# A change to a kernel

A Trainium2 kernel in raw Bass. Each change is traced through the code before it is run; then its result is given, and at the end why.

## The inputs

From the reference program:

~~~python
kernel_name = 'mk_early_fusion_embed_d1_tok_img768_r4_4c2aba'
~~~

The reference program's inputs, by name, type and shape:

~~~text
x: float32 [16, 3, 112, 112]
x_txt: int32 [16, 128]
L0_tok_W: float32 [192, 768]
L0_tok_b: float32 [192]
L0_txt_color_W: float32 [4, 64]
L0_txt_shape_W: float32 [4, 64]
L0_txt_quantity_W: float32 [4, 64]
L0_txt_special_W: float32 [6, 192]
L0_attn_w_qkv: float32 [576, 192]
L0_attn_w_out: float32 [192, 192]
L0_attn_b_out: float32 [192]
L0_ffn_w1: float32 [192, 96]
L0_ffn_b1: float32 [96]
L0_ffn_w2: float32 [96, 8]
L0_ffn_b2: float32 [8]
L0_ffn_down_w: float32 [8, 192, 256]
L0_ffn_down_b: float32 [8, 256]
L0_ffn_up_w: float32 [8, 256, 192]
L0_ffn_gamma: float32 [192]
L0_ffn_beta: float32 [192]
~~~

## The kernel

This version passes the check below. Parts that the changes do not touch are left out, as marked.

~~~python
from contextlib import ExitStack
import numpy as np
import concourse.bass as bass
# ... lines 4 to 9 stand in the diff
AX_X = mybir.AxisListType.X
B = 16
NI, NT = 49, 128
N = NI + NT
T = B * N
C = 192
CP = C // 2
H, D = 12, 16
NUM = N // 4
KP = 6
NPATCH = B * NI
VOC = 70
E, ED = 8, 256
LN_EPS = 1e-5
GATE_EPS = 1e-8
BLK = 472
NBLK = T // BLK
TT = 118
SUB = BLK // TT
TPAD = T + 16
QW = 192
REST = N - 128
PW = 64 + REST
UNITS = 3
PAIRS = H // 2
NPAIR = B * PAIRS
PER = 2 * PAIRS
NIT = NPAIR // PER
GROUPS = PAIRS // 2
T0W = 128 + PW + 128
# ... lines 40 to 48 stand in the diff
def pair_steps(first, last):
    return range(-2 if first else 0, PER + (DRAIN if last else 0))
def looped(eng, body):
    body(0, True, False)
    with eng.Fori(1, NIT - 1, 1) as it:
        body(it, False, False)
# ... lines 55 to 108 stand in the diff
        q_st, k_st, o = [None] * 2, [None] * 2, 0
        for u in range(2):
            q_st[u], o = carve(area_a, o, [128, H, QW], BF16)
            k_st[u], o = carve(area_a, o, [128, H, N], BF16)
        part, o = [None] * 2, 0
        rest = [None] * 2
# ... lines 115 to 128 stand in the diff
        n_mv = sb("n_mv", [TT, NTILE, 2])
        n_var = sb("n_var", [TT, NTILE])
        n_rstd = sb("n_rstd", [TT, NTILE])
        hn_b = [sb(f"hn_b{u}", [CP, 2, QW]) for u in range(2)]
# ... lines 133 to 152 stand in the diff
        expl = sb("expl", [TT, NTILE, E])
        kept = sb("kept", [TT, NTILE, E])
        sum_k = sb("sum_k", [TT, NTILE])
        sum_e = sb("sum_e", [TT, NTILE])
        gate = sb("gate", [TT, NTILE, E])
        gate_b = sb("gate_b", [TT, SUB, E])
        stats = sb("stats", [TT, SUB, 6])
# ... lines 160 to 166 stand in the diff
        onehot_done, embed_mm, embed_img, embed_txt = (sem(n) for n in
            ("onehot_done", "embed_mm", "embed_img", "embed_txt"))
        h_tp, n_stat, n_mv_done, n_var_done, n_rstd_done, xn_done, xn_tp, hn_done, h2_out, h2b_done = (
            sem(n) for n in ("h_tp", "n_stat", "n_mv_done", "n_var_done", "n_rstd_done", "xn_done", "xn_tp",
                             "hn_done", "h2_out", "h2b_done"))
        qk_mm, part_a, rest_a, part_b, part_c, pad_stored = (sem(n) for n in
            ("qk_mm", "part_a", "rest_a", "part_b", "part_c", "pad_stored"))
        parts_stored = [sem(f"parts_stored{u}") for u in range(2)]
        hnb_in = [sem(f"hnb_in{u}") for u in range(2)]
        stack_in = [sem(f"stack_in{u}") for u in range(2)]
        s_mm_b, s_mm, max_b, max_done, exp1_b, exp1_a, rsum_done, att_done, tr_mm, exp2_done, pv_mm = (sem(n) for n in
            ("s_mm_b", "s_mm", "max_b", "max_done", "exp1_b", "exp1_a", "rsum_done", "att_done", "tr_mm", "exp2_done", "pv_mm"))
        v_mm, v_out, o_out, sum2_tp, rsum2_done, rep_done, rsum2_tp, onorm_done, proj_mm, h_added = (sem(n) for n in
            ("v_mm", "v_out", "o_out", "sum2_tp", "rsum2_done", "rep_done", "rsum2_tp", "onorm_done", "proj_mm", "h_added"))
        g1_mm, g1_done, logit_mm, logit_done, route_dve, route_exp = (sem(n) for n in
            ("g1_mm", "g1_done", "logit_mm", "logit_done", "route_dve", "route_exp"))
        down_mm, z_done, up_mm, acc_done = (sem(n) for n in
            ("down_mm", "z_done", "up_mm", "acc_done"))
# ... lines 185 to 252 stand in the diff
            sp.dma_start(out_v[:, 0:SUB, :], y_out[:]).then_inc(y_stored, 16)
            with sp.Fori(1, NBLK, 1) as i:
                sp.wait_ge(y_done, i + 1)
                sp.dma_start(out_v[:, bass.ds(i * SUB, SUB), :], y_out[:]).then_inc(y_stored, 16)
            sp.wait_ge(y_stored, 16 * NBLK)
# ... lines 258 to 263 stand in the diff
                    for k in range(KP):
# ... lines 265 to 314 stand in the diff
                def scores(k):
                    h, u = 2 * (k % PAIRS), k // PAIRS % 2
                    if k % PAIRS == 0:
                        pe.wait_ge(stack_in[u], it * 256 + 256 * (k // PAIRS // 2 + 1))
                    wait(pe, exp1_b, PER * it + k)
                    for e in range(2):
                        last = mm(bank[2][64 * e:64 * e + 64, 0:N], q_st[u][:, h + e, 128:QW],
# ... lines 322 to 386 left out
                for s in pair_steps(first, last_it):
# ... lines 388 to 396 left out
                        sums_back((s - 4) // 2)
                    if s % PAIRS == 5 and live((s + 1) // PAIRS, PAIRS):
                        v_proj((s + 1) // PAIRS)
# ... lines 400 to 421 stand in the diff
                    for half in range(2):
# ... lines 423 to 432 stand in the diff
                        pe.wait_ge(acc_done, E * i + e - 1)
                    for s in range(SUB):
                        for half in range(2):
                            last = mm(bank[4 + 2 * (e % 2) + s // 2][0:TT, C * (s % 2):C * (s % 2) + C],
                                      z[e % 2][:, half, TT * s:TT * s + TT], w_up[:, 2 * e + half, :],
                                      start=(half == 0), stop=(half == 1))
                    last.then_inc(up_mm, 1)
# ... lines 440 to 447 left out
        @block.scalar
        def _(act):
            fn = nc.scalar.activation
# ... lines 451 to 481 stand in the diff
                        act.wait_ge(rest_a, q + 1)
                        fn(part[u][:, 3 + t, :], rest[u][:, t, :], ACT.Copy).then_inc(part_b, 1)
            def attention(it, first, last_it):
                def live(k, unit=1):
                    return (not first or k >= 0) and (not last_it or k < PER // unit)
                def exp1(k, units):
                    src = [bank[k % 2][:, 0:N], bank[k % 2][:, N:2 * N], bank[2][:, 0:N]]
                    for w in units:
                        ins = fn(e1[k % 2][:, w, :], src[w], ACT.Exp, bias=neg_max[k % 2][:, w:w + 1],
# ... lines 491 to 509 left out
                for s in pair_steps(first, last_it):
# ... lines 511 to 514 left out
                    if live(s + 2):
                        act.wait_ge(max_b, PER * it + s + 3)
# ... lines 517 to 519 left out
                    if live(s + 2):
                        act.wait_ge(max_done, PER * it + s + 3)
                        exp1(s + 2, (0, 1)).then_inc(exp1_a, 1)
# ... lines 523 to 536 stand in the diff
                        act.wait_ge(down_mm, 2 * E * i + 2 * e + half + 1)
                        if half == 0 and not (first and e < 2):
                            act.wait_ge(up_mm, E * i + e - 1)
                        fn(z[e % 2][:, half, :], bank[(2 * e + half) % 4][:, 0:BLK], ACT.Gelu,
                           bias=down_b[:, 2 * e + half:2 * e + half + 1]).then_inc(z_done, 1)
# ... lines 542 to 545 left out
        def _(dve):
# ... lines 547 to 554 left out
            dve.wait_ge(zeroed, 1)
            for u in range(2):
# ... lines 557 to 612 stand in the diff
                def maxima(k):
                    dve.wait_ge(s_mm_b, PER * it + k + 1)
                    v.tensor_reduce(neg_max[k % 2][:, 2:3], bank[2][:, 0:N], AX_X, ALU.max, negate=True)\
                        .then_inc(max_b, 1)
                    dve.wait_ge(s_mm, PER * it + k + 1)
# ... lines 618 to 657 left out
            def logits(n):
                dve.wait_ge(logit_mm, n + 1)
# ... lines 660 to 669 stand in the diff
            flat = [TT, NTILE, E * E]
            v.tensor_reduce(top[:], logit[:], AX_X, ALU.max).then_inc(fin_dve, 1)
            v.tensor_tensor(cmp_ge, of_j, of_e, ALU.is_ge).then_inc(fin_dve, 1)
            v.tensor_tensor(cmp_gt[:], of_j, of_e, ALU.is_gt).then_inc(fin_dve, 1)
            dve.wait_ge(fin_dve, 1)
            v.tensor_tensor(shifted[:], logit[:], top[:].unsqueeze(2).to_broadcast([TT, NTILE, E]),
                            ALU.subtract).then_inc(route_dve, 1)
            dve.wait_ge(fin_dve, 3)
# ... lines 678 to 701 left out
            def experts(i, first):
# ... lines 703 to 730 left out
                v.tensor_tensor(acc, acc, gamma[:].unsqueeze(1).to_broadcast([TT, SUB, C]), ALU.mult)\
                    .then_inc(fin_dve, 1)
                dve.wait_ge(fin_dve, 15 + 3 * i)
                dve.wait_ge(h2b_done, 1)
                wait(dve, y_stored, 16 * i)
                v.tensor_tensor(y_out[:], acc, h2b[:, bass.ds(i * SUB, SUB), :], ALU.add).then_inc(y_done, 1)
            experts(0, True)
            with dve.Fori(1, NBLK, 1) as i:
                experts(i, False)
# ... lines 740 to 764 stand in the diff
                    wait(pool, rsum2_tp, PER // 2 * it + j)
                    g.tensor_tensor(rsum2_rep[:].rearrange("p c j d -> p (c j) d"),
# ... lines 767 to 775 stand in the diff
            def experts(i, first):
                pool.wait_ge(mv_done, i + 1)
                g.tensor_tensor(vy[:], mv[:, :, 1], eps[:].to_broadcast([TT, SUB]), ALU.add).then_inc(vy_done, 1)
# ... lines 779 to 784 left out
def constants():
    f = np.float32
    q = np.arange(128)
    k = np.arange(N)
    def mask(rows):
        return np.where((rows % NUM)[:, None] == (k % NUM)[None, :], f(0.5), f(1.0)).astype(f)
    pos = np.arange(NT, dtype=f)[:, None]
    inv = np.exp(-(np.arange(0, C, 2, dtype=f) / f(C)) * f(np.log(10000.0))).astype(f)
    ang = (pos * inv).astype(f)
    pe = np.stack([np.sin(ang), np.cos(ang)], axis=-1).reshape(NT, C).astype(f)
    scale = np.where(np.arange(2 * C) < C, f(D) ** f(-0.5), f(1.0)).astype(f)
    e = np.arange(E)
    return {
        "iota": np.arange(VOC, dtype=f)[:, None],
        "pe": pe.T.reshape(2, CP, NT).transpose(1, 0, 2),
        "eps": np.full((TT, 1), LN_EPS, f),
        "neg_half": np.full((128, 1), -0.5, f),
        "qk_scale": scale.reshape(3, 128).T,
        "ident": np.eye(128, dtype=f),
        "mask_a": mask(q),
        "mask_b": mask(128 + q % 64),
        "mask_r": np.roll(mask(q), REST, axis=1),
        "earlier": np.broadcast_to((e[None, :] < e[:, None]).astype(f), (TT, E, E)),
    }
def kernel(**inputs):
    import concourse.bacc as bacc
    from concourse.bass_utils import run_bass_kernel_spmd
    i = {k: np.asarray(v) for k, v in inputs.items()}
    def chunks(w):
# ... lines 814 to 819 stand in the diff
        "b_tok": i["L0_tok_b"].reshape(2, CP).T,
# ... lines 821 to 835 stand in the diff
    aps = {k: nc.dram_tensor(f"in_{k}", v.shape, mybir.dt.from_np(v.dtype), kind="ExternalInput").ap()
           for k, v in arrays.items()}
# ... lines 838 to 841 left out
~~~

## The check

Each version is built for the chip and then run in the instruction-level simulator with its race detector on. The run must end, and the outputs must be finite and agree with the reference within bounds. A version can fail by a data race, a semaphore race, a deadlock, NaN or inf, wrong values, a read of memory that it has not written, or a refusal by the build. The simulator fills memory that was never written with NaN and refuses most reads of bytes that still belong to an earlier tile.

## Change 1, to the kernel above

~~~diff
--- before.py
+++ after.py
@@ -4,6 +4,7 @@
 from concourse import mybir
 F32 = mybir.dt.float32
 BF16 = mybir.dt.bfloat16
+F32R = mybir.dt.float32r
 I32 = mybir.dt.int32
 ALU = mybir.AluOpType
 ACT = mybir.ActivationFunctionType
@@ -40,9 +41,19 @@
 AT1 = 192
 AT2 = AT1 + N
 ATW = AT2 + 192
+NTILE = NBLK * SUB
+F0, F1 = 128, C - 128
+WCHUNK = 256
 DRAIN = 5
 Q_PART = [0, 0, 0, 1, 1, 1, 2, 2]
 K_PART = [0, 1, 2, 0, 1, 2, 0, 1]
+EARLY = (("ident", (128, 128)), ("w_qk", (CP, 2, 2 * C)), ("qk_scale", (128, 3)),
+         ("neg_half", (128, 1)), ("eps", (TT, 1)))
+LATE = (("mask_a", (128, N)), ("mask_r", (128, N)), ("mask_b", (128, N)), ("w_v", (CP, 2, C)),
+        ("w_o", (128, GROUPS, C)), ("b_o", (CP, 2)), ("b1", (CP, 1)), ("w2", (CP, E)),
+        ("earlier", (TT, E, E)), ("down_b", (128, 2 * E)))
+def words(shape):
+    return int(np.prod(shape[1:]))
 def wait(eng, sem, value):
     if not (isinstance(value, int) and value <= 0):
         eng.wait_ge(sem, value)
@@ -55,54 +66,55 @@
     body(NIT - 1, False, True)
 def build(nc, a, out):
     with ExitStack() as ctx:
-        def sb(name, shape, dt=F32):
-            return ctx.enter_context(nc.sbuf_tensor(name, shape, dt))
+        def sb(name, shape, dt=F32, phase=ctx):
+            return phase.enter_context(nc.sbuf_tensor(name, shape, dt))
         def sem(name):
             return ctx.enter_context(nc.semaphore(name))
         bank = [ctx.enter_context(nc.psum_tensor(f"bank{i}", [128, 512], F32)) for i in range(8)]
         parts_dram = nc.dram_tensor("qk_parts", (3, 2 * C, TPAD), BF16).ap()
         hT = sb("hT", [CP, 2, T])
-        hn = sb("hn", [CP, 2, TPAD])
-        w_tok = sb("w_tok", [128, KP, C])
         b_tok = sb("b_tok", [CP, 2])
         table = sb("table", [VOC, C])
         iota = sb("iota", [VOC, 1])
         pe_sb = sb("pe_sb", [CP, 2, NT])
-        neg_half = sb("neg_half", [128, 1])
-        eps = sb("eps", [TT, 1])
         one = sb("one", [128, 1])
-        w_qk = sb("w_qk", [CP, 2, 2 * C])
-        qk_scale = sb("qk_scale", [128, 3])
-        w_v = sb("w_v", [CP, 2, C])
-        w_o = sb("w_o", [128, GROUPS, C])
-        b_o = sb("b_o", [CP, 2])
-        ident = sb("ident", [128, 128])
-        mask_a = sb("mask_a", [128, N])
-        mask_r = sb("mask_r", [128, N])
-        mask_b = sb("mask_b", [128, N])
-        w1 = sb("w1", [CP, 2, CP])
-        b1 = sb("b1", [CP, 1])
-        w2 = sb("w2", [CP, E])
+        early = sb("early", [128, sum(words(s) for _, s in EARLY)])
+        late = sb("late", [128, sum(words(s) for _, s in LATE)])
+        w1_hi = sb("w1_hi", [128, CP], F32R)
+        w1_lo = sb("w1_lo", [128, CP], F32R)
+        w1_1 = sb("w1_1", [128, CP], F32R)
         b2 = sb("b2", [TT, E])
-        earlier = sb("earlier", [TT, E, E])
-        down_b = sb("down_b", [128, 2 * E])
         gamma = sb("gamma", [TT, C])
         beta = sb("beta", [TT, C])
         zero = sb("zero", [128, 16], BF16)
-        area_a = sb("area_a", [128, 8960])
-        area_b = sb("area_b", [128, 7168])
         area_c = sb("area_c", [128, 7264])
+        with ExitStack() as until_attention:
+            area_b, area_h, area_a, area_d = (
+                sb(name, [128, size], phase=until_attention) for name, size in
+                (("area_b", 9216), ("area_h", 2 * TPAD), ("area_a", 8960), ("area_d", 5440)))
+        wd_hi, wd_lo, wd_1 = (sb(name, [128, E * ED], F32R) for name in ("wd_hi", "wd_lo", "wd_1"))
+        w_up = sb("w_up", [128, 2 * E, C])
+        x_hi, x_lo, x1_hi, x1_lo = (sb(name, [128, T], F32R) for name in ("x_hi", "x_lo", "x1_hi", "x1_lo"))
+        area_e = sb("area_e", [128, 9216 + 2 * TPAD + 8960 + 5440 - 9216 - 4 * T])
         def carve(area, at, shape, dt=F32):
             n = int(np.prod(shape[1:]))
-            words = n if dt is not BF16 else n // 2
-            v = area[0:shape[0], at:at + words]
+            size = n if dt is not BF16 else n // 2
+            v = area[0:shape[0], at:at + size]
             if dt is not F32:
                 v = v.bitcast(dt)
             names = ["x", "y", "z"][:len(shape) - 1]
             if len(names) > 1:
                 v = v.rearrange(f"p ({' '.join(names)}) -> p {' '.join(names)}",
                                 **dict(zip(names[1:], shape[2:])))
-            return v, at + words
+            return v, at + size
+        packed = {}
+        for area, fields in ((early, EARLY), (late, LATE)):
+            o = 0
+            for name, shape in fields:
+                packed[name], o = carve(area, o, list(shape))
+        (ident, w_qk, qk_scale, neg_half, eps, mask_a, mask_r, mask_b, w_v, w_o, b_o, b1, w2, earlier,
+         down_b) = (packed[name] for name, _ in EARLY + LATE)
+        hn, o = carve(area_h, 0, [CP, 2, TPAD])
         x_patch, o = carve(area_a, 0, [128, KP, NPATCH])
         tok_i, o = carve(area_a, o, [VOC, B * NT], I32)
         onehot, o = carve(area_a, o, [VOC, B * NT])
@@ -115,14 +127,21 @@
         for u in range(2):
             part[u], o = carve(area_b, o, [128, 9, BLK], BF16)
             rest[u], o = carve(area_b, o, [128, 3, BLK])
-        w_down, o = carve(area_b, 0, [CP, 2, E * ED])
-        w_up, o = carve(area_b, o, [128, 2 * E, C])
-        NTILE = NBLK * SUB
-        h2b, o = carve(area_a, 0, [TT, NTILE, C])
-        xn, o = carve(area_c, 0, [TT, NTILE, C])
+        wd_raw, o = carve(area_c, 0, [128, E * ED])
+        wd_1_raw, o = carve(area_c, o, [128, E * ED])
+        w1_raw, o = carve(area_c, o, [128, CP])
+        w1_1_raw, o = carve(area_c, o, [128, CP])
+        h2b, o = carve(area_e, 0, [TT, NTILE, C])
+        cmp_ge, o = carve(area_e, o, [TT, NTILE, E, E])
+        cmp_gt, _ = carve(area_e, o, [TT, NTILE, E, E])
         z = [None] * 2
         for u in range(2):
-            z[u], o = carve(area_c, o, [128, 2, BLK])
+            z[u], o = carve(area_e, o, [128, 2, BLK])
+        xn, o = carve(area_c, 0, [TT, NTILE, C])
+        w_tok, _ = carve(area_c, o, [128, KP, C])
+        xd = [None] * 2
+        for u in range(2):
+            xd[u], o = carve(area_c, o, [TT, SUB, 2 * F1])
         acc, o = carve(area_c, o, [TT, SUB, C])
         y_out = sb("y_out", [TT, SUB, C])
         n_stats = sb("n_stats", [TT, NTILE, 6])
@@ -133,20 +152,21 @@
         v_lo = [sb(f"v_lo{u}", [128, H, 2 * D]) for u in range(2)]
         v_hi = [sb(f"v_hi{u}", [128, H, 2 * D]) for u in range(2)]
         neg_max = [sb(f"neg_max{u}", [128, UNITS]) for u in range(2)]
-        e1 = [sb(f"e1_{u}", [128, UNITS, N]) for u in range(2)]
+        e1, att, p_lo, p_hi, o_norm, o = [None] * 2, [None] * 2, [None] * 4, [None] * 4, [None] * 2, 0
+        for u in range(2):
+            e1[u], o = carve(area_d, o, [128, UNITS, N])
+            att[u], o = carve(area_d, o, [128, ATW])
+            o_norm[u], o = carve(area_d, o, [128, GROUPS, N])
+        for u in range(4):
+            p_lo[u], o = carve(area_d, o, [128, T0W])
+            p_hi[u], o = carve(area_d, o, [128, N])
         sum1 = [sb(f"sum1_{u}", [128, UNITS]) for u in range(2)]
         rsum1 = [sb(f"rsum1_{u}", [128, UNITS]) for u in range(2)]
-        att = [sb(f"att{u}", [128, ATW]) for u in range(2)]
-        p_lo = [sb(f"p_lo{u}", [128, T0W]) for u in range(4)]
-        p_hi = [sb(f"p_hi{u}", [128, N]) for u in range(4)]
         o_raw = [sb(f"o_raw{u}", [128, N]) for u in range(2)]
         rsum2 = sb("rsum2", [128, 2, 4])
         rsum2_rep = sb("rsum2_rep", [128, 2, 4, 2 * D])
-        o_norm = [sb(f"o_norm{u}", [128, GROUPS, N]) for u in range(2)]
         g1 = [sb(f"g1_{u}", [CP, BLK]) for u in range(2)]
         logit = sb("logit", [TT, NBLK * SUB, E])
-        cmp_ge, _ = carve(area_c, NTILE * C, [TT, NTILE, E, E])
-        cmp_gt = sb("cmp_gt", [TT, NTILE, E, E])
         top = sb("top", [TT, NTILE])
         rank = sb("rank", [TT, NTILE, E])
         shifted = sb("shifted", [TT, NTILE, E])
@@ -160,7 +180,9 @@
         mv = sb("mv", [TT, SUB, 2])
         rstd_y = sb("rstd_y", [TT, SUB])
         vy = sb("vy", [TT, SUB])
-        patch_in, text_in, const_in = sem("patch_in"), sem("text_in"), sem("const_in")
+        patch_in, text_in, early_in, late_in = (sem(n) for n in ("patch_in", "text_in", "early_in", "late_in"))
+        w_hi_done, w_lo_done = sem("w_hi_done"), sem("w_lo_done")
+        x_lo_done = sem("x_lo_done")
         expert_w_in = sem("expert_w_in")
         preset = sem("preset")
         zeroed = sem("zeroed")
@@ -185,68 +207,76 @@
         gate_cp, fin_dve, stats_seen, mv_done, vy_done, rstdy_done, y_done, y_stored = (sem(n) for n in
             ("gate_cp", "fin_dve", "stats_seen", "mv_done", "vy_done", "rstdy_done", "y_done", "y_stored"))
         block = ctx.enter_context(nc.Block())
+        TXT_BANK = (4, 5, 7)
+        NWCHUNK = E * ED // WCHUNK
         IMG_BLKS, IMG_N = 2, NPATCH // 2
         TXT_BLKS, TXT_B = 4, 4
         def batches_before(tokens):
             return -(-tokens // N)
         def blk(t, n, width=BLK):
             return t[:, :, bass.ds(n * BLK, width)]
-        CONSTS = 25
+        TEXT_DMAS = 1 + 1 + 4 * (1 + 4 + 1) + 2
+        LATE_DMAS = 4
         @block.sync
         def _(sp):
             def load(dst, src, s):
                 sp.dma_start(dst, src).then_inc(s, 16)
-            load(w_tok[:], a["w_tok"], patch_in)
+            load(tok_i, a["tokens"].partition_broadcast(VOC), text_in)
+            load(iota[:], a["iota"], text_in)
+            for i in range(4):
+                load(table[16 * i:16 * i + 16, 0:64], a["color"][i, :].partition_broadcast(16), text_in)
+                for j in range(4):
+                    load(table[16 * j + i:16 * j + 16:4, 64:128], a["shape"], text_in)
+                load(table[i:64:4, 128:C], a["quantity"][i, :].partition_broadcast(16), text_in)
+            load(table[64:VOC, :], a["special"], text_in)
+            load(pe_sb[:], a["pe"], text_in)
+            load(w_tok, a["w_tok"], patch_in)
             load(b_tok[:], a["b_tok"], patch_in)
             for k in range(KP):
                 load(x_patch[:, k, :], a["x_patch"][:, k, :], patch_in)
-            load(tok_i, a["tokens"].partition_broadcast(VOC), text_in)
-            for i in range(4):
-                load(table[16 * i:16 * i + 16, 0:64], a["color"][i, :].partition_broadcast(16), text_in)
-            for i in range(16):
-                load(table[4 * i:4 * i + 4, 64:128], a["shape"][i % 4, :].partition_broadcast(4), text_in)
-                load(table[4 * i:4 * i + 4, 128:C], a["quantity"], text_in)
-            load(table[64:VOC, :], a["special"], text_in)
-            load(iota[:], a["iota"], text_in)
-            load(pe_sb[:], a["pe"], text_in)
-            for dst, name in ((neg_half, "neg_half"), (eps, "eps"), (w_qk, "w_qk"),
-                              (qk_scale, "qk_scale"), (w_v, "w_v"), (w_o, "w_o"), (b_o, "b_o"),
-                              (ident, "ident"), (mask_a, "mask_a"), (mask_b, "mask_b"), (mask_r, "mask_r"),
-                              (w1, "w1"),
-                              (b1, "b1"), (w2, "w2"), (earlier, "earlier"), (down_b, "down_b")):
-                load(dst[:], a[name], const_in)
-            load(b2[:], a["b2"].partition_broadcast(TT), const_in)
-            load(gamma[:], a["gamma"].partition_broadcast(TT), const_in)
-            load(beta[:], a["beta"].partition_broadcast(TT), const_in)
+            load(early[:], a["early"], early_in)
+            load(late[:], a["late"], late_in)
+            load(b2[:], a["b2"].partition_broadcast(TT), late_in)
+            load(gamma[:], a["gamma"].partition_broadcast(TT), late_in)
+            load(beta[:], a["beta"].partition_broadcast(TT), late_in)
             sp.wait_ge(preset, 1)
             for t in range(9):
                 load(parts_dram[t // 3, 128 * (t % 3):128 * (t % 3) + 128, T:TPAD], zero[:], pad_stored)
+            def stacks(u, tok):
+                for s in range(8):
+                    rows = slice(16 * s, 16 * s + 16)
+                    load(q_st[u][rows], parts_dram[Q_PART[s], 0:C, bass.ds(tok, QW)]
+                         .rearrange("(h d) n -> d h n", d=D), stack_in[u])
+                    load(k_st[u][rows], parts_dram[K_PART[s], C:2 * C, bass.ds(tok, N)]
+                         .rearrange("(h d) n -> d h n", d=D), stack_in[u])
             for n in range(NBLK):
                 sp.wait_ge(part_c, 3 * n + 3)
                 for k in range(3):
                     load(parts_dram[k, :, n * BLK:(n + 1) * BLK].rearrange("(t p) n -> p t n", p=128),
                          part[n % 2][:, 3 * k:3 * k + 3, :], parts_stored[n % 2])
-            sp.wait_ge(hn_done, NBLK)
+                if n == 1:
+                    sp.wait_ge(parts_stored[0], 48)
+                if n in (1, 2):
+                    load(hn_b[n - 1][:], hn[:, :, (n - 1) * N:(n - 1) * N + QW], hnb_in[n - 1])
+                    stacks(n - 1, (n - 1) * N)
             for u in range(2):
                 sp.wait_ge(parts_stored[u], 48 * NBLK // 2)
             sp.wait_ge(pad_stored, 16 * 9)
-            sp.wait_ge(embed_txt, 2 * TXT_BLKS)
-            sp.wait_ge(embed_img, 2 * IMG_BLKS)
+            sp.wait_ge(hn_done, NBLK)
+            sp.wait_ge(xn_tp, NBLK)
+            for dst, name in ((wd_raw, "wd_0"), (wd_1_raw[0:F1], "wd_1"), (wd_1_raw[F1:], "wd_1"),
+                              (w1_raw, "w1_0"), (w1_1_raw[0:F1], "w1_1"), (w1_1_raw[F1:], "w1_1"),
+                              (w_up[:], "w_up")):
+                load(dst, a[name], expert_w_in)
             def loads(it, first, last):
                 for u in range(2):
+                    if first:
+                        continue
                     tok = it * (2 * N) + u * N
                     wait(sp, v_mm, 2 * it + u - 1)
                     wait(sp, s_mm, PER * it + PAIRS * (u - 1))
                     load(hn_b[u][:], hn[:, :, bass.ds(tok, QW)], hnb_in[u])
-                    for s in range(8):
-                        rows = slice(16 * s, 16 * s + 16)
-                        load(q_st[u][rows], parts_dram[Q_PART[s], 0:C, bass.ds(tok, QW)]
-                             .rearrange("(h d) n -> d h n", d=D), stack_in[u])
-                        load(k_st[u][rows], parts_dram[K_PART[s], C:2 * C, bass.ds(tok, N)]
-                             .rearrange("(h d) n -> d h n", d=D), stack_in[u])
-                if first:
-                    load(w_down, a["w_down"], expert_w_in)
-                    load(w_up, a["w_up"], expert_w_in)
+                    stacks(u, tok)
             looped(sp, loads)
             out_v = out.rearrange("(t p) c -> p t c", p=TT)
             sp.wait_ge(y_done, 1)
@@ -258,6 +288,14 @@
         @block.tensor
         def _(pe):
             mm, tp = nc.tensor.matmul, nc.tensor.transpose
+            for i in range(TXT_BLKS):
+                pe.wait_ge(onehot_done, i + 1)
+                for m in range(2):
+                    q = 2 * i + m
+                    if q >= 3:
+                        pe.wait_ge(embed_txt, q - 2)
+                    mm(bank[TXT_BANK[q % 3]][0:CP, 0:512], table[:, CP * m:CP * m + CP],
+                       onehot[:, 512 * i:512 * i + 512], start=True, stop=True).then_inc(embed_mm, 1)
             pe.wait_ge(patch_in, 16 * (2 + KP))
             for i in range(IMG_BLKS):
                 for m in range(2):
@@ -265,50 +303,56 @@
                         last = mm(bank[2 * i + m][0:CP, 0:IMG_N], w_tok[:, k, CP * m:CP * m + CP],
                                   x_patch[:, k, IMG_N * i:IMG_N * (i + 1)], start=(k == 0), stop=(k == KP - 1))
                     last.then_inc(embed_mm, 1)
-            pe.wait_ge(text_in, 16 * (1 + 4 + 32 + 3))
-            pe.wait_ge(onehot_done, 1)
-            for i in range(TXT_BLKS):
-                for m in range(2):
-                    q = 2 * i + m
-                    if q >= 3:
-                        pe.wait_ge(embed_txt, q - 2)
-                    mm(bank[4 + q % 3][0:CP, 0:512], table[:, CP * m:CP * m + CP],
-                       onehot[:, 512 * i:512 * i + 512], start=True, stop=True).then_inc(embed_mm, 1)
-            def norm(base, n):
-                for u in range(2):
+            def norm_in(base, n):
+                u = n % 2
+                if base:
+                    pe.wait_ge(h_added, batches_before((n + 1) * BLK))
+                else:
+                    pe.wait_ge(embed_img, 2 * IMG_BLKS)
+                    pe.wait_ge(embed_txt, 2 * TXT_BLKS)
+                if n >= 2:
+                    pe.wait_ge(hn_done, base + n - 1)
                     if base:
-                        pe.wait_ge(h_added, batches_before((n + u + 1) * BLK))
-                    else:
-                        pe.wait_ge(embed_img, 2 * IMG_BLKS)
-                        pe.wait_ge(embed_txt, 2 * TXT_BLKS)
-                    for s in range(SUB):
-                        t = SUB * (n + u) + s
-                        for c in range(2):
-                            last = tp(bank[2 * u + s // 2][0:TT, C * (s % 2) + CP * c:][:, 0:CP],
-                                      hT[:, c, TT * t:TT * t + TT], ident[0:CP, 0:CP])
-                    last.then_inc(h_tp, 1)
-                for u in range(2):
-                    pe.wait_ge(xn_done, base + n + u + 1)
-                    if base:
-                        pe.wait_ge(h2_out, n + u + 1)
-                    for s in range(SUB):
-                        for c in range(2):
-                            last = tp(bank[2 * u + c][0:CP, TT * s:TT * s + TT],
-                                      xn[:, SUB * (n + u) + s, CP * c:CP * c + CP], ident[0:TT, 0:TT])
-                    last.then_inc(xn_tp, 1)
-            pe.wait_ge(const_in, 16 * 19)
-            for n in range(0, NBLK, 2):
-                norm(0, n)
-                for u in range(2):
-                    pe.wait_ge(hn_done, n + u + 1)
+                        pe.wait_ge(x_lo_done, n - 1)
+                for s in range(SUB):
+                    t = SUB * n + s
+                    for c in range(2):
+                        last = tp(bank[2 * u + s // 2][0:TT, C * (s % 2) + CP * c:][:, 0:CP],
+                                  hT[:, c, TT * t:TT * t + TT], ident[0:CP, 0:CP])
+                last.then_inc(h_tp, 1)
+            def norm_out(base, n):
+                u = n % 2
+                pe.wait_ge(xn_done, base + n + 1)
+                if base:
+                    pe.wait_ge(h2_out, n + 1)
+                for s in range(SUB):
+                    for c in range(2):
+                        if base:
+                            src = xn[:, SUB * n + s, 0:F0] if c == 0 else xd[u][:, s, :]
+                        else:
+                            src = xn[:, SUB * n + s, CP * c:CP * c + CP]
+                        last = tp(bank[2 * u + c][0:src.shape[-1], TT * s:TT * s + TT], src, ident[0:TT, 0:TT])
+                last.then_inc(xn_tp, 1)
+            pe.wait_ge(early_in, 16)
+            norm_in(0, 0)
+            norm_in(0, 1)
+            for n in range(NBLK + 1):
+                if n < NBLK:
+                    norm_out(0, n)
+                if n >= 1:
+                    pe.wait_ge(hn_done, n)
                     for t in range(3):
-                        q = 3 * (n + u) + t
+                        q = 3 * (n - 1) + t
                         if q >= 3:
                             pe.wait_ge(rest_a, q - 2)
                         for c in range(2):
                             last = mm(bank[4 + t][:, 0:BLK], w_qk[:, c, 128 * t:128 * t + 128],
-                                      hn[:, c, (n + u) * BLK:(n + u + 1) * BLK], start=(c == 0), stop=(c == 1))
+                                      hn[:, c, (n - 1) * BLK:n * BLK], start=(c == 0), stop=(c == 1))
                         last.then_inc(qk_mm, 1)
+                if n + 2 < NBLK:
+                    norm_in(0, n + 2)
+            pe.wait_ge(late_in, 16 * LATE_DMAS)
+            pe.wait_ge(rest_a, 3 * NBLK)
             def attention(it, first, last_it):
                 def live(k, unit=1):
                     return (not first or k >= 0) and (not last_it or k < PER // unit)
@@ -400,22 +444,32 @@
                     if s % PAIRS == 3 and live((s - 9) // PAIRS, PAIRS):
                         out_proj((s - 9) // PAIRS)
             looped(pe, attention)
-            for n in range(0, NBLK, 2):
-                norm(NBLK, n)
-                for u in range(2):
-                    pe.wait_ge(hn_done, NBLK + n + u + 1)
-                    for c in range(2):
-                        last = mm(bank[4 + u][0:CP, 0:BLK], w1[:, c, :], hn[:, c, (n + u) * BLK:(n + u + 1) * BLK],
-                                  start=(c == 0), stop=(c == 1))
-                    last.then_inc(g1_mm, 1)
-                for u in range(2):
-                    pe.wait_ge(g1_done, n + u + 1)
-                    wait(pe, logit_done, n + u)
+            def split_products(dst, cols, w_hi, w_lo, w_1, tokens):
+                pairs = ((w_hi, x_hi), (w_lo, x_hi), (w_hi, x_lo), (w_1, x1_hi), (w_1, x1_lo))
+                for n, (w, x) in enumerate(pairs):
+                    last = mm(dst, w[:, cols], x[:, tokens], start=(n == 0), stop=(n == len(pairs) - 1))
+                return last
+            norm_in(NBLK, 0)
+            norm_in(NBLK, 1)
+            pe.wait_ge(w_lo_done, 2 * NWCHUNK + 2)
+            for n in range(NBLK + 2):
+                if n < NBLK:
+                    norm_out(NBLK, n)
+                if n >= 2:
+                    pe.wait_ge(g1_done, n - 1)
+                    wait(pe, logit_done, n - 2)
                     for s in range(SUB):
-                        last = mm(bank[6][0:TT, E * s:E * s + E], g1[u][:, TT * s:TT * s + TT], w2[:],
+                        last = mm(bank[6][0:TT, E * s:E * s + E], g1[n % 2][:, TT * s:TT * s + TT], w2,
                                   start=True, stop=True)
                     last.then_inc(logit_mm, 1)
-            pe.wait_ge(expert_w_in, 32)
+                if 1 <= n <= NBLK:
+                    pe.wait_ge(hn_done, NBLK + n)
+                    pe.wait_ge(x_lo_done, n)
+                    split_products(bank[4 + (n - 1) % 2][0:CP, 0:BLK], slice(0, CP), w1_hi, w1_lo, w1_1,
+                                   slice((n - 1) * BLK, n * BLK)).then_inc(g1_mm, 1)
+                if n + 2 < NBLK:
+                    norm_in(NBLK, n + 2)
+            pe.wait_ge(expert_w_in, 16 * 7)
             pe.wait_ge(logit_done, NBLK)
             def experts(i, first):
                 def down(e):
@@ -423,10 +477,9 @@
                         q = 2 * e + half
                         if not (first and q < 4):
                             pe.wait_ge(z_done, 2 * E * i + q - 3)
-                        for c in range(2):
-                            last = mm(bank[q % 4][:, 0:BLK], w_down[:, c, ED * e + 128 * half:][:, 0:128],
-                                      hn[:, c, bass.ds(i * BLK, BLK)], start=(c == 0), stop=(c == 1))
-                        last.then_inc(down_mm, 1)
+                        at = ED * e + 128 * half
+                        split_products(bank[q % 4][:, 0:BLK], slice(at, at + 128), wd_hi, wd_lo, wd_1,
+                                       bass.ds(i * BLK, BLK)).then_inc(down_mm, 1)
                 def up(e):
                     pe.wait_ge(z_done, 2 * E * i + 2 * e + 2)
                     if not (first and e < 2):
@@ -451,31 +504,28 @@
             act.wait_ge(patch_in, 16 * (2 + KP))
             for i in range(IMG_BLKS):
                 for m in range(2):
-                    act.wait_ge(embed_mm, 2 * i + m + 1)
+                    act.wait_ge(embed_mm, 2 * TXT_BLKS + 2 * i + m + 1)
                     dst = hT[:, m, i * 8 * N:(i + 1) * 8 * N].rearrange("p (b n) -> p b n", n=N)[:, :, 0:NI]
                     fn(dst, bank[2 * i + m][0:CP, 0:IMG_N].rearrange("p (b n) -> p b n", n=NI), ACT.Identity,
                        bias=b_tok[:, m:m + 1]).then_inc(embed_img, 1)
-            def norm(base, n):
-                if base:
-                    for u in range(2):
-                        act.wait_ge(n_stat, base + n + u + 1)
-                        for s in range(0, SUB, 2):
-                            ins = fn(h2b[:, SUB * (n + u) + s:SUB * (n + u) + s + 2, :],
-                                     bank[2 * u + s // 2][0:TT, 0:2 * C], ACT.Copy)
-                        ins.then_inc(h2_out, 1)
-                for u in range(2):
-                    act.wait_ge(xn_tp, base + n + u + 1)
+            def residual(n):
+                act.wait_ge(n_stat, NBLK + n + 1)
+                for s in range(0, SUB, 2):
+                    ins = fn(h2b[:, SUB * n + s:SUB * n + s + 2, :], bank[2 * (n % 2) + s // 2][0:TT, 0:2 * C], ACT.Copy)
+                ins.then_inc(h2_out, 1)
+            act.wait_ge(early_in, 16)
+            for n in range(NBLK + 1):
+                if n < NBLK:
+                    act.wait_ge(xn_tp, n + 1)
                     for c in range(2):
-                        ins = fn(hn[:, c, (n + u) * BLK:(n + u + 1) * BLK], bank[2 * u + c][0:CP, 0:BLK], ACT.Copy)
+                        ins = fn(hn[:, c, n * BLK:(n + 1) * BLK], bank[2 * (n % 2) + c][0:CP, 0:BLK], ACT.Copy)
                     ins.then_inc(hn_done, 1)
-            act.wait_ge(const_in, 16 * 19)
-            for n in range(0, NBLK, 2):
-                norm(0, n)
-                for u in range(2):
-                    if n >= 2:
-                        act.wait_ge(parts_stored[u], 24 * n)
+                if n >= 1:
+                    u = (n - 1) % 2
+                    if n >= 3:
+                        act.wait_ge(parts_stored[u], 48 * ((n - 1) // 2))
                     for t in range(3):
-                        q = 3 * (n + u) + t
+                        q = 3 * (n - 1) + t
                         act.wait_ge(qk_mm, q + 1)
                         fn(part[u][:, t, :], bank[4 + t][:, 0:BLK], ACT.Copy,
                            scale=qk_scale[:, t:t + 1]).then_inc(part_a, 1)
@@ -523,14 +573,21 @@
             looped(act, attention)
             for u in range(2):
                 act.wait_ge(hnb_in[u], 16 * B // 2)
-            for n in range(0, NBLK, 2):
-                norm(NBLK, n)
-                for u in range(2):
-                    act.wait_ge(g1_mm, n + u + 1)
-                    fn(g1[u][:], bank[4 + u][0:CP, 0:BLK], ACT.Gelu, bias=b1[:]).then_inc(g1_done, 1)
+            residual(0)
+            for n in range(NBLK + 1):
+                if n < NBLK:
+                    act.wait_ge(xn_tp, NBLK + n + 1)
+                    for c, dst in enumerate((x_hi, x1_hi)):
+                        ins = fn(dst[:, n * BLK:(n + 1) * BLK], bank[2 * (n % 2) + c][:, 0:BLK], ACT.Copy)
+                    ins.then_inc(hn_done, 1)
+                if n + 1 < NBLK:
+                    residual(n + 1)
+                if n >= 1:
+                    act.wait_ge(g1_mm, n)
+                    fn(g1[n % 2][:], bank[4 + (n - 1) % 2][0:CP, 0:BLK], ACT.Gelu, bias=b1).then_inc(g1_done, 1)
             act.wait_ge(route_dve, 1)
             fn(expl[:], shifted[:], ACT.Exp).then_inc(route_exp, 1)
-            act.wait_ge(fin_dve, 5)
+            act.wait_ge(fin_dve, 6)
             def experts(i, first):
                 for e in range(E):
                     for half in range(2):
@@ -557,56 +614,63 @@
                 for e in range(2):
                     v.memset(v_hi[u][64 * e:64 * e + REST, e::2, D:2 * D], 1.0)
             v.memset(zero[:], 0.0).then_inc(preset, 1)
-            dve.wait_ge(text_in, 16 * (1 + 4 + 32 + 3))
-            v.tensor_scalar(onehot, tok_i, float(VOC - 1), iota[:, 0:1], ALU.min, ALU.is_equal)\
-                .then_inc(onehot_done, 1)
+            dve.wait_ge(text_in, 16 * TEXT_DMAS)
+            for i in range(TXT_BLKS):
+                cols = slice(512 * i, 512 * i + 512)
+                v.tensor_scalar(onehot[:, cols], tok_i[:, cols], float(VOC - 1), iota[:, 0:1], ALU.min, ALU.is_equal)\
+                    .then_inc(onehot_done, 1)
             for i in range(TXT_BLKS):
                 for m in range(2):
                     q = 2 * i + m
-                    dve.wait_ge(embed_mm, 2 * IMG_BLKS + q + 1)
+                    dve.wait_ge(embed_mm, q + 1)
                     dst = hT[:, m, i * TXT_B * N:(i + 1) * TXT_B * N].rearrange("p (b n) -> p b n", n=N)[:, :, NI:N]
                     v.scalar_tensor_tensor(
-                        out=dst, in0=bank[4 + q % 3][0:CP, :].rearrange("p (b n) -> p b n", n=NT),
+                        out=dst, in0=bank[TXT_BANK[q % 3]][0:CP, :].rearrange("p (b n) -> p b n", n=NT),
                         scalar=float(C) ** 0.5, in1=pe_sb[:, m, :].unsqueeze(1).to_broadcast([CP, TXT_B, NT]),
                         op0=ALU.mult, op1=ALU.add).then_inc(embed_txt, 1)
-            def norm(base, n):
-                for u in range(2):
-                    k = base + n + u + 1
-                    t0 = SUB * (n + u)
-                    dve.wait_ge(h_tp, k)
-                    for s in range(SUB):
-                        ins = v.bn_stats(n_stats[:, t0 + s, :],
-                                         bank[2 * u + s // 2][0:TT, C * (s % 2):C * (s % 2) + C])
-                    ins.then_inc(n_stat, 1)
-                    dve.wait_ge(n_stat, k)
-                    for s in range(SUB):
-                        ins = v.bn_aggr(n_mv[:, t0 + s, :], n_stats[:, t0 + s, :])
-                    ins.then_inc(n_mv_done, 1)
-                for u in range(2):
-                    k = base + n + u + 1
-                    dve.wait_ge(n_rstd_done, k)
+            def statistics(base, n):
+                k, t0 = base + n + 1, SUB * n
+                dve.wait_ge(h_tp, k)
+                for s in range(SUB):
+                    ins = v.bn_stats(n_stats[:, t0 + s, :],
+                                     bank[2 * (n % 2) + s // 2][0:TT, C * (s % 2):C * (s % 2) + C])
+                ins.then_inc(n_stat, 1)
+                dve.wait_ge(n_stat, k)
+                for s in range(SUB):
+                    ins = v.bn_aggr(n_mv[:, t0 + s, :], n_stats[:, t0 + s, :])
+                ins.then_inc(n_mv_done, 1)
+            def normalised(base, n):
+                dve.wait_ge(n_rstd_done, base + n + 1)
+                if base:
+                    dve.wait_ge(h2_out, n + 1)
+                    wait(dve, xn_tp, base + n - 1 if n >= 2 else 0)
+                for s in range(SUB):
+                    t = SUB * n + s
+                    src = bank[2 * (n % 2) + s // 2][0:TT, C * (s % 2):C * (s % 2) + C]
                     if base:
-                        dve.wait_ge(h2_out, n + u + 1)
-                    for s in range(SUB):
-                        t = SUB * (n + u) + s
-                        ins = v.tensor_scalar(xn[:, t, :], bank[2 * u + s // 2][0:TT, C * (s % 2):C * (s % 2) + C],
-                                              n_mv[:, t, 0:1], n_rstd[:, t:t + 1], ALU.subtract, ALU.mult)
-                    ins.then_inc(xn_done, 1)
-            dve.wait_ge(const_in, 16 * 19)
-            dve.wait_ge(embed_img, 2 * IMG_BLKS)
-            dve.wait_ge(embed_txt, 2 * TXT_BLKS)
-            def split(n):
-                for t in range(3):
-                    dve.wait_ge(part_a, 3 * n + t + 1)
-                    if n >= 2 and t == 0:
-                        dve.wait_ge(part_c, 3 * (n - 1))
-                    v.scalar_tensor_tensor(
-                        out=rest[n % 2][:, t, :], in0=bank[4 + t][:, 0:BLK], scalar=qk_scale[:, t:t + 1],
-                        in1=part[n % 2][:, t, :], op0=ALU.mult, op1=ALU.subtract).then_inc(rest_a, 1)
-            for n in range(0, NBLK, 2):
-                norm(0, n)
-                split(n)
-                split(n + 1)
+                        v.tensor_scalar(xd[n % 2][:, s, :].rearrange("p (r f) -> p r f", r=2),
+                                        src[:, F0:C].unsqueeze(1).to_broadcast([TT, 2, F1]),
+                                        n_mv[:, t, 0:1], n_rstd[:, t:t + 1], ALU.subtract, ALU.mult)
+                    ins = v.tensor_scalar(xn[:, t, :], src, n_mv[:, t, 0:1], n_rstd[:, t:t + 1],
+                                          ALU.subtract, ALU.mult)
+                ins.then_inc(xn_done, 1)
+            dve.wait_ge(early_in, 16)
+            statistics(0, 0)
+            for n in range(NBLK + 1):
+                if n < NBLK:
+                    normalised(0, n)
+                if n + 1 < NBLK:
+                    statistics(0, n + 1)
+                if n >= 1:
+                    u = (n - 1) % 2
+                    for t in range(3):
+                        dve.wait_ge(part_a, 3 * (n - 1) + t + 1)
+                        if n >= 3 and t == 0:
+                            dve.wait_ge(part_c, 3 * (n - 2))
+                        v.scalar_tensor_tensor(
+                            out=rest[u][:, t, :], in0=bank[4 + t][:, 0:BLK], scalar=qk_scale[:, t:t + 1],
+                            in1=part[u][:, t, :], op0=ALU.mult, op1=ALU.subtract).then_inc(rest_a, 1)
+            dve.wait_ge(late_in, 16 * LATE_DMAS)
             def attention(it, first, last_it):
                 def live(k, unit=1):
                     return (not first or k >= 0) and (not last_it or k < PER // unit)
@@ -660,10 +724,21 @@
                 v.tensor_tensor(logit[:, SUB * n:SUB * n + SUB, :],
                                 bank[6][0:TT, 0:SUB * E].rearrange("p (s e) -> p s e", e=E),
                                 b2[:].unsqueeze(1).to_broadcast([TT, SUB, E]), ALU.add).then_inc(logit_done, 1)
-            for n in range(0, NBLK, 2):
-                norm(NBLK, n)
-                logits(n)
-                logits(n + 1)
+            statistics(NBLK, 0)
+            for n in range(NBLK + 2):
+                if n < NBLK:
+                    normalised(NBLK, n)
+                if n + 1 < NBLK:
+                    statistics(NBLK, n + 1)
+                if n < NBLK:
+                    dve.wait_ge(hn_done, NBLK + n + 1)
+                    cols = slice(n * BLK, (n + 1) * BLK)
+                    for c, (lo, hi) in enumerate(((x_lo, x_hi), (x1_lo, x1_hi))):
+                        ins = v.tensor_tensor(lo[:, cols], bank[2 * (n % 2) + c][:, 0:BLK], hi[:, cols].bitcast(F32),
+                                              ALU.subtract)
+                    ins.then_inc(x_lo_done, 1)
+                if n >= 2:
+                    logits(n - 2)
             dve.wait_ge(logit_done, NBLK)
             of_e = logit[:].unsqueeze(3).to_broadcast([TT, NTILE, E, E])
             of_j = logit[:].unsqueeze(2).to_broadcast([TT, NTILE, E, E])
@@ -740,25 +815,41 @@
         @block.gpsimd
         def _(pool):
             g = nc.gpsimd
-            def norm(base, n):
-                for u in range(2):
-                    k = base + n + u + 1
-                    t = slice(SUB * (n + u), SUB * (n + u + 1))
-                    pool.wait_ge(n_mv_done, k)
-                    g.tensor_tensor(n_var[:, t], n_mv[:, t, 1], eps[:].to_broadcast([TT, SUB]), ALU.add)\
-                        .then_inc(n_var_done, 1)
-                    pool.wait_ge(n_var_done, k)
-                    g.tensor_tensor(n_rstd[:, t], n_var[:, t], neg_half[0:TT, :].to_broadcast([TT, SUB]), ALU.pow)\
-                        .then_inc(n_rstd_done, 1)
+            def deviation(base, n):
+                k, t = base + n + 1, slice(SUB * n, SUB * n + SUB)
+                pool.wait_ge(n_mv_done, k)
+                g.tensor_tensor(n_var[:, t], n_mv[:, t, 1], eps.to_broadcast([TT, SUB]), ALU.add)\
+                    .then_inc(n_var_done, 1)
+                pool.wait_ge(n_var_done, k)
+                g.tensor_tensor(n_rstd[:, t], n_var[:, t], neg_half[0:TT, :].to_broadcast([TT, SUB]), ALU.pow)\
+                    .then_inc(n_rstd_done, 1)
             pool.wait_ge(preset, 1)
-            pool.wait_ge(const_in, 16 * 19)
-            for n in range(0, NBLK, 2):
-                norm(0, n)
-                for u in range(2):
+            pool.wait_ge(early_in, 16)
+            deviation(0, 0)
+            for n in range(NBLK + 1):
+                if n + 1 < NBLK:
+                    deviation(0, n + 1)
+                if n >= 1:
+                    u = (n - 1) % 2
                     for t in range(3):
-                        pool.wait_ge(part_b, 3 * (n + u) + t + 1)
+                        pool.wait_ge(part_b, 3 * (n - 1) + t + 1)
                         g.tensor_tensor(part[u][:, 6 + t, :], rest[u][:, t, :], part[u][:, 3 + t, :],
                                         ALU.subtract).then_inc(part_c, 1)
+            def split_weights(n, hi, lo, raw, hi_lo, raw_1):
+                ones = one[:].to_broadcast([128, raw.shape[-1]])
+                g.tensor_tensor(hi, raw, ones, ALU.mult).then_inc(w_hi_done, 1)
+                g.tensor_tensor(hi_lo, raw_1, ones, ALU.mult).then_inc(w_hi_done, 1)
+                pool.wait_ge(w_hi_done, 2 * n + 1)
+                g.tensor_tensor(lo, raw, hi.bitcast(F32), ALU.subtract).then_inc(w_lo_done, 1)
+                pool.wait_ge(w_lo_done, 2 * n + 1)
+                g.tensor_tensor(hi_lo[F1:], raw_1[F1:], hi_lo[F1:].bitcast(F32), ALU.subtract).then_inc(w_lo_done, 1)
+                pool.wait_ge(w_lo_done, 2 * n + 2)
+            def split_chunk(n):
+                if n < NWCHUNK:
+                    c = slice(WCHUNK * n, WCHUNK * (n + 1))
+                    split_weights(n, wd_hi[:, c], wd_lo[:, c], wd_raw[:, c], wd_1[:, c], wd_1_raw[:, c])
+                elif n == NWCHUNK:
+                    split_weights(n, w1_hi[:], w1_lo[:], w1_raw, w1_1[:], w1_1_raw)
             def attention(it, first, last_it):
                 for j in range(PER // 2):
                     pool.wait_ge(rsum2_done, PER // 2 * it + j + 1)
@@ -767,9 +858,15 @@
                                     rsum2[:].rearrange("p c j -> p (c j)").unsqueeze(2).to_broadcast([128, 8, 2 * D]),
                                     one[:].unsqueeze(2).to_broadcast([128, 8, 2 * D]), ALU.mult)\
                         .then_inc(rep_done, 1)
+                    if first:
+                        if j == 0:
+                            pool.wait_ge(expert_w_in, 16 * 7)
+                        split_chunk(j)
+                    if last_it:
+                        split_chunk(PER // 2 + j)
             looped(pool, attention)
-            for n in range(0, NBLK, 2):
-                norm(NBLK, n)
+            for n in range(NBLK):
+                deviation(NBLK, n)
             pool.wait_ge(h2_out, NBLK)
             g.tensor_tensor(h2b, h2b, beta[:].unsqueeze(1).to_broadcast([TT, NTILE, C]), ALU.add)\
                 .then_inc(h2b_done, 1)
@@ -814,6 +911,20 @@
         return w.reshape(2, CP, -1).transpose(1, 0, 2)
     w_o = np.zeros((4, 32, GROUPS, C), np.float32)
     w_o[:, :D] = i["L0_attn_w_out"].T.reshape(GROUPS, 4, D, C).transpose(1, 2, 0, 3)
+    w_down = i["L0_ffn_down_w"].transpose(1, 0, 2).reshape(C, E * ED)
+    fields = {
+        "w_qk": chunks(i["L0_attn_w_qkv"][:2 * C].T), "w_v": chunks(i["L0_attn_w_qkv"][2 * C:].T),
+        "w_o": w_o, "b_o": i["L0_attn_b_out"].reshape(2, CP).T, "b1": i["L0_ffn_b1"].reshape(CP, 1),
+        "w2": i["L0_ffn_w2"], "down_b": i["L0_ffn_down_b"].reshape(2 * E, 128).T,
+        **constants(),
+    }
+    def packed(names):
+        out = np.zeros((128, sum(words(s) for _, s in names)), np.float32)
+        at = 0
+        for name, shape in names:
+            out[:shape[0], at:at + words(shape)] = fields[name].reshape(shape[0], -1)
+            at += words(shape)
+        return out
     arrays = {
         "x_patch": i["x"].reshape(B, 3, 7, 2, 8, 7, 16).transpose(4, 6, 1, 3, 0, 2, 5).reshape(128, KP, NPATCH),
         "w_tok": i["L0_tok_W"].reshape(C, 2, 8, 16, 3).transpose(2, 3, 4, 1, 0).reshape(128, KP, C),
@@ -821,15 +932,12 @@
         "tokens": i["x_txt"].reshape(B * NT),
         "color": i["L0_txt_color_W"], "shape": i["L0_txt_shape_W"],
         "quantity": i["L0_txt_quantity_W"], "special": i["L0_txt_special_W"],
-        "w_qk": chunks(i["L0_attn_w_qkv"][:2 * C].T), "w_v": chunks(i["L0_attn_w_qkv"][2 * C:].T),
-        "w_o": w_o.reshape(128, GROUPS, C), "b_o": i["L0_attn_b_out"].reshape(2, CP).T,
-        "w1": chunks(i["L0_ffn_w1"]), "b1": i["L0_ffn_b1"].reshape(CP, 1),
-        "w2": i["L0_ffn_w2"], "b2": i["L0_ffn_b2"],
-        "w_down": i["L0_ffn_down_w"].reshape(E, 2, CP, ED).transpose(2, 1, 0, 3).reshape(CP, 2, E * ED),
-        "down_b": i["L0_ffn_down_b"].reshape(2 * E, 128).T,
+        "w1_0": i["L0_ffn_w1"][:F0], "w1_1": i["L0_ffn_w1"][F0:], "b2": i["L0_ffn_b2"],
+        "wd_0": w_down[:F0], "wd_1": w_down[F0:],
         "w_up": i["L0_ffn_up_w"].reshape(2 * E, 128, C).transpose(1, 0, 2),
         "gamma": i["L0_ffn_gamma"], "beta": i["L0_ffn_beta"],
-        **constants(),
+        "iota": fields["iota"], "pe": fields["pe"],
+        "early": packed(EARLY), "late": packed(LATE),
     }
     arrays = {k: np.ascontiguousarray(v) for k, v in arrays.items()}
     nc = bacc.Bacc("TRN2", target_bir_lowering=False, num_devices=1)
~~~

### Trace

1. Hunks in order.
- Constants: F32R, NTILE=24, F0=128, F1=64, WCHUNK=256, and the EARLY and LATE packings.
- Memory: `area_b/h/a/d` are released, then `wd_*`, `w_up`, `x_*` and `area_e` are allocated over them. `xd`, `w_tok` and the raw weights are carved from `area_c`; e1, att, o_norm, p_lo and p_hi from `area_d`.
- Semaphores: `const_in` becomes `early_in`/`late_in`; `w_hi_done`, `w_lo_done` and `x_lo_done` are new.
- SP: text loads come first, stacks for u=0,1 are loaded early, and there are seven expert weight DMAs.
- PE: text embedding comes first on banks 4,5,7; the norm is split into `norm_in`/`norm_out`; both norm loops are skewed; `split_products` is new.
- ACT, DVE, Pool: matching skewed loops, with weight splitting on Pool during attention.
- Host: packed arrays, w1_0/1 and wd_0/1.

2. Does the overlay fit? T=2832 and TPAD=2848. `area_b` 9216 words equals 3·2048+3072. The other three hold 5696+8960+5440=20096; `x_*` takes 11328, leaving `area_e` 8768. Its use is h2b 4608, cmp_ge to 6144, then cmp_gt to 7680 or z to 8032. `area_d` needs 2·(531+561+531)+4·(369+177)=5430 of 5440. `area_c`: raw weights 4288, and xn 4608 + xd 1024 + acc 768 = 6400 of 7264. All fit.

3. SBUF total in words: hT 5664, small embed tensors 452, early 901, late 1582, w1 parts 288, b2/gamma/beta/zero 400, area_c 7264, overlay 29312, y_out 768, norm statistics 240, hn_b 768, v_lo/v_hi 1536, small maxima and sums 18, o_raw 354, rsum2 pair 264, g1 944, routing and the rest about 1296. That is about 52051 words, or 208204 bytes, plus a few hundred bytes of rounding. The Trainium skill puts the usable space near 208 KiB, 212992 bytes, so this fits.

4. Text loads. TEXT_DMAS = 1+1+24+2 = 28, and the printed loads are tokens, iota, 4·6, special and pe = 28. Rows `16*j+i:16*j+16:4` are four rows 16j+i+4s receiving shape[s]; the old rule was shape[(r//4)%4]=s. Quantity row r%4 also agrees. PE lost its `text_in` wait, but `onehot_done` comes after DVE's `text_in` wait of 448.

5. Embedding counts: PE increments `embed_mm` 8 times for text, then 4 for images. ACT waits for 8+2i+m+1, DVE for q+1. Text reuse of a bank at q=3 waits for `embed_txt` 1. Consistent.

6. Early stacks. At n=1 SP has waited for `part_c` 6, so hn blocks 0 and 1 exist and the embedding in `area_a` is finished. `sp.wait_ge(parts_stored[0], 48)` lands block 0, tokens 0..471; the stacks read 0..191 and 177..368. Each stack_in[u] receives 16 DMAs=256, which `scores` expects. Covered.

7. Part buffers: at n=3 ACT waits for `parts_stored[0]` 48, block 0 stored; DVE waits for `part_c` 3 before rewriting rest[0]. At n=6, block 5 waits for 96, blocks 1 and 3. Right.

8. Can expert loads overwrite live bytes? They follow all `part_c`, both `parts_stored` at 144, and `xn_tp` 6. Pool writes wd_hi only after `expert_w_in` 112, seven DMAs, so part and rest are dead.

9. Weight split: NWCHUNK=8. The first iteration does chunks 0..5; the last does 6, 7 and w1 at 8; later indices do nothing. `w_lo_done` ends at 18, which PE awaits. The hi_lo subtraction waits for the third Pool op. Each Q7 core takes its share of instructions in order, so that op finished on every core implies the second finished too. xn overwrites the raw weights only after `n_rstd_done` from Pool, beyond its wait for 18.

10. Is the product complete? w_1 holds [hi; lo] of the 64 tail rows, and x1 is the tail duplicated through `xd`; the five pairs form the intended sum. Missing ACT waits on `late_in` are covered because its attention work follows PE, which waits for 64.

11. Second norm, banks. norm_in(NBLK,2) overwrites banks 0,1 after `hn_done` 7 and `x_lo_done` 1, both readers of block 0. DVE reads for x_lo follow ACT's `hn_done`. n=0,1,2 can advance: residual(1) needs statistics(1), fed by the norm_in issued before the loop. No cycle appears.

12. g1 in the skewed loops: do producer and consumer choose the same buffer? ACT, at its n: `act.wait_ge(g1_mm, n)` then `fn(g1[n % 2][:], bank[4 + (n - 1) % 2]...)`. This is block n-1, so block b goes to g1[(b+1)%2].
- n=1: block 0 goes to g1[1].
- n=2: block 1 goes to g1[0].
- n=6: block 5 goes to g1[0].
PE, at its n: `pe.wait_ge(g1_done, n - 1)` then `g1[n % 2][:, TT * s:TT * s + TT]`. This is block n-2, so block b is read from g1[b%2].
- n=2: block 0 is read from g1[0].
- n=3: block 1 is read from g1[1].
- n=7: block 5 is read from g1[1].
The parities are opposite.

13. Could g1[0] hold something by PE's n=2? Its first write is ACT n=2, behind `g1_mm` 2. PE emits that increment with split_products for block 1, after the logits matmuls in the same trip. So on every schedule the read comes before any write. `g1` is its own `sb` allocation, not an overlay, and no printed preset touches it; the old code wrote it only at the Gelu. The first logits matmul therefore takes never-written bytes, NaN in the simulator.

14. Is it also a race? ACT's write of g1[0] waits for `g1_mm` 2, after that read; at n=3 PE reads g1[1] with block 0's data, before ACT overwrites it behind `g1_mm` 3. The accesses are ordered, merely to the wrong buffer. Later blocks would get logits of the preceding block.

15. Remaining: ACT's `fin_dve` wait moves 5→6, fitting z over cmp_gt; the deciding DVE lines are partly left out. The routing steps come after the g1 read anyway.

16. Ranking: the g1 parity fault is certain and is met at the first logits matmul. Forecast: the version fails on a read of g1[0] that nothing has written. The same event could be reported as NaN; if the memory happened to be finite, the gates would still be wrong.

Verdict before the run: it reads memory that it has not written, or goes out of bounds (chance of passing: 4 in 100).

### Result

The version read memory that it had not written, or went out of bounds.

~~~text
RuntimeError: Attempt to read data for sbuf tensor g1_0 (id: 56) accessed memory that's uninitialized
~~~

## Trying a fix

Steps 12 and 13 found this fault. The message's `g1_0` is `g1[0]`, which PE reads at n=2 while block 0 sits in `g1[1]`. The added ACT line with `fn(g1[n % 2][:], ...)` sets it off; with PE's read left as it is, its index must follow block n-1, as its bank index does.

~~~diff
--- before.py
+++ after.py
@@ -585,5 +585,5 @@
                 if n >= 1:
                     act.wait_ge(g1_mm, n)
-                    fn(g1[n % 2][:], bank[4 + (n - 1) % 2][0:CP, 0:BLK], ACT.Gelu, bias=b1).then_inc(g1_done, 1)
+                    fn(g1[(n - 1) % 2][:], bank[4 + (n - 1) % 2][0:CP, 0:BLK], ACT.Gelu, bias=b1).then_inc(g1_done, 1)
             act.wait_ge(route_dve, 1)
             fn(expl[:], shifted[:], ACT.Exp).then_inc(route_exp, 1)
~~~

Block b is now written to and read from `g1[b % 2]`. A rewrite at ACT n waits for `g1_mm` n, which PE emits after its logits reads of block n-3, so reuse stays ordered. No count or space changes. What remains is a fault hidden behind the first one: the overlay of `z` on `cmp_gt` rests on partly left-out `fin_dve` lines, and the expert products and final values have not yet been checked. A pass is more likely than not. Chance of passing: 85 in 100.

The patched version passed the check.

The run confirms that, with the writer's index changed, the version passes the whole check, including the expert products and final values that the forecast left open. It does not prove each other hunk by itself, and the patched version was not run on a chip. The patch cures the fault: it adds no wait, and gives up no overlap and no part of the change.

## Why change 1 failed

Two engines that meet in a rotating buffer have to pick the same buffer for the same block; a count orders their accesses but does not choose the buffer. The rule on unwritten bytes comes from the check, the order of events from the code. In the old loop both sides used `g1[u]` for block n + u, which protected them.

A chip would be harmed (not run): by the code, block 0 would get leftover bytes and blocks 1 to 5 the preceding block's activations, giving wrong logits and wrong gates.

The trace in hindsight. The forecast before the first run was right. Step 12 decided it by tabulating the writer's and the reader's buffer per block, and step 13 showed that no write of `g1[0]` can come before the first read. Step 14's shifted logits for later blocks come from the same index, so the patched version does not have them. The result settles step 16's doubt whether the event would be reported as NaN: the checker stopped at the read. Step 15 rested partly on left-out DVE lines for `fin_dve`, and the patched version passed with that wait as it stands. Step 3 estimated "the rest"; the failing version was built and got as far as running, so space was no obstacle.

To carry over. When a loop is skewed so that two engines handle the same block at different trip numbers, rewrite each rotating-buffer index in terms of the block number on both sides and compare them; matching semaphore counts do not show that the buffers match.
